# A change to a kernel

A Trainium2 kernel in raw Bass. Each change is traced through the code before it is run; then its result is given, and at the end why.

## The inputs

From the reference program:

~~~python
kernel_name = 'mk_perceiver_d2_seqx_r8_f1fff7'
~~~

The reference program's inputs, by name, type and shape:

~~~text
x: float32 [2, 128, 256]
ctx_2048: float32 [2, 2048, 256]
mask_BxS2_bk0: bool [2, 2048]
L0_attn_A_log: float32 [256, 16]
L0_attn_D: float32 [256]
L0_attn_W_xproj: float32 [288, 256]
L0_ffn_W: float32 [256, 256]
L0_ffn_bias: float32 [256]
L0_ffn_rw1: float32 [64, 256]
L0_ffn_rb1: float32 [64]
L0_ffn_rw2: float32 [32, 64]
L0_ffn_rb2: float32 [32]
L0_ffn_A: float32 [16, 16, 256]
L0_ffn_B: float32 [16, 256, 16]
L0_ffn_gates: float32 [16]
L1_attn_Wq: float32 [256, 2048]
L1_attn_bq: float32 [2048]
L1_attn_Wc: float32 [256, 1]
L1_attn_bc: float32 [1]
L1_attn_Wk: float32 [256, 128]
L1_attn_bk: float32 [128]
L1_attn_Wv: float32 [256, 128]
L1_attn_bv: float32 [128]
L1_attn_Wlk: float32 [256, 2048]
L1_attn_blk: float32 [2048]
L1_attn_Wlv: float32 [256, 2048]
L1_attn_blv: float32 [2048]
L1_attn_qn_w: float32 [128]
L1_attn_kn_w: float32 [128]
L1_attn_sink_k: float32 [16, 128]
L1_attn_sink_v: float32 [16, 128]
L1_attn_Wo: float32 [2048, 256]
L1_attn_bo: float32 [256]
L1_ffn_W1: float32 [8, 256, 512]
L1_ffn_b1: float32 [8, 512]
L1_ffn_W2: float32 [8, 512, 512]
L1_ffn_b2: float32 [8, 512]
L1_ffn_W3: float32 [8, 512, 256]
L1_ffn_b3: float32 [8, 256]
L1_ffn_Wg: float32 [256, 8]
L1_ffn_bg: float32 [8]
~~~

## The kernel

This version passes the check below. Parts that the changes do not touch are left out, as marked.

~~~python
import math
from contextlib import ExitStack
import numpy as np
import concourse.bass as bass
from concourse import mybir
F32 = mybir.dt.float32
F32R = mybir.dt.float32r
BF16 = mybir.dt.bfloat16
U32 = mybir.dt.uint32
U8 = mybir.dt.uint8
ALU = mybir.AluOpType
ACT = mybir.ActivationFunctionType
X_AXIS = mybir.AxisListType.X
P = 128
NB = 2
D = 256
KD = D // P
# ... lines 18 to 21 left out
NHG = H0 // HPG
# ... lines 23 to 30 left out
HIDE = -1.0e30
NS = 16
# ... lines 33 to 36 left out
NH, HD, BLK, NC = 16, 128, 16, 8
SW = P + NC + 1
ROPE = 64
HALF = ROPE // 2
# ... lines 41 to 44 left out
W1, W2, W3 = KD * FF, MF * FF, MF * D
RAW = 4
def view(region, start, words, dtype=F32):
    part = region[:, start:start + words]
    return part if dtype == F32 else part.bitcast(dtype)
def perceiver_program(nc, io, out):
    ctx = ExitStack()
    sems = {}
    with ctx:
        def sb(name, shape, dt=F32):
            return ctx.enter_context(nc.sbuf_tensor(name, shape, dt))
        def S(name):
            if name not in sems:
                sems[name] = ctx.enter_context(nc.semaphore(name))
            return sems[name]
        with nc.sbuf_tensor("reg_a", [P, 16384], F32) as reg_a, nc.sbuf_tensor("reg_b", [P, 26112], F32) as reg_b:
# ... lines 61 to 78 left out
        p3 = [reg_b[:, 16384 + 2048 * b:16384 + 2048 * (b + 1)] for b in range(NB)]
# ... lines 80 to 112 left out
        cb = sb("cb", [P, 5 * P + 2 * NS], BF16)
        identb = cb[:, 0:P]
        hide_q = cb[:, P:2 * P]
        hide_k = cb[:, 2 * P:3 * P]
        hide_s = cb[:, 3 * P:3 * P + SW]
        pick = cb[0:3 * 2 * NS, 5 * P:5 * P + 2 * NS]
# ... lines 119 to 121 left out
        x = [sb(f"x{b}", [P, D]) for b in range(NB)]
        xn = [sb(f"xn{b}", [P, D]) for b in range(NB)]
# ... lines 124 to 129 left out
        tmp = [sb(f"tmp{b}", [P, D]) for b in range(NB)]
        tmp2 = [sb(f"tmpb{b}", [P, D]) for b in range(NB)]
# ... lines 132 to 136 left out
        o_all = [oreg[:, 1024 * b:1024 * (b + 1)].rearrange("p (g u j w) -> p g u j w", g=NHG, u=2, j=HPG)
# ... lines 138 to 147 left out
        o_sb = sb("o_sb", [P, P])
        wx = sb("wx", [P, KD, D + 3 * 2 * NS])
# ... lines 150 to 153 left out
        w_lora = sb("w_lora", [P, KD, 2 * D])
        w_up = oreg[:, 256:768].rearrange("p (k n) -> p k n", k=KD)
        rw1 = oreg[:, 768:896].rearrange("p (k n) -> p k n", k=KD)
        rb1 = sb("rb1", [HID0, 1])
        rw2 = sb("rw2", [HID0, NE0])
        rb2 = sb("rb2", [P, NE0])
        gates = sb("gates", [P, NE0])
        bias0 = reg_b[:, 12288:12544]
        top8 = [sb(f"top8_{b}", [P, 8]) for b in range(NB)]
        idx8 = [sb(f"idx8_{b}", [P, 8], U32) for b in range(NB)]
        idxf = [sb(f"idxf_{b}", [P, 8]) for b in range(NB)]
        logit = [sb(f"logit{b}", [P, NE0]) for b in range(NB)]
        coef = [sb(f"coef{b}", [P, NE0]) for b in range(NB)]
        coef2 = [sb(f"coefb{b}", [P, NE0]) for b in range(NB)]
        small = [sb(f"small{b}", [P, 8]) for b in range(NB)]
# ... lines 169 to 175 stand in the diff
        wq_n = tab[:, 128:256]
        wk_n = tab[:, 256:384]
        ct = {"q": tab[:, 384:448], "k": tab[:, 448:512], "e": tab[:, 512:576]}
        st = {"q": tab[:, 576:640], "k": tab[:, 640:704], "e": tab[:, 704:768]}
        cose = tab[:, 768:832]
        sine = tab[:, 832:896]
        w_n = {"q": wq_n, "k": wk_n, "e": wk_n}
        bias48 = tab[:, 896:1024]
        split48 = view(tab, 1024, 192, BF16).rearrange("p (t d) -> p t d", t=3)
        res48 = tab[:, 1216:1344]
        b_out = tab[:, 1344:1600]
        sinkT = tab[:, 1600:1616]
        w_c = tab[:, 1616:1618]
# ... lines 189 to 204 left out
        ps = ctx.enter_context(nc.psum_tensor("ps", [P, 8, 512], F32))
        score_a = [ps[:, 0:2, :], ps[:, 2:4, :]]
        score_b = [ps[:, 4, :], ps[:, 5, :]]
        def bank(b, i, cols=512):
            return ps[:, 4 * b + i, 0:cols]
        side = ps[:, 6, 256:512]
        def bankb(i):
            return ps[:, i, :].bitcast(BF16)
        block = ctx.enter_context(nc.Block())
        @block.sync
        def _(sp):
# ... lines 216 to 221 left out
            load(cb[:, :], io["cb"], "const_in")
# ... lines 223 to 228 left out
            for g in range(NG):
# ... lines 230 to 233 left out
                for part, at in enumerate(((0, 3, 5), (1, 4), (2,))):
                    sp.wait_ge(S(f"k{part + 1}_done"), (2, 2 + HPG)[b])
                    for t in at:
                        for half in range(2):
                            row = 2 * hg + half
                            sp.dma_start(kS[g % 3][t:QROWS:PARTS, half, :, :],
                                         ks3[b][part][row::2 * NHG, :, :]).then_inc(S(f"kS_in{g % 3}"), 16)
# ... lines 241 to 292 left out
            for j, (name, count) in enumerate((("m3_done", 1), ("hc_done", KD * NB), ("y_ps", 2))):
                sp.wait_ge(S(name), count)
# ... lines 295 to 321 left out
        def _(pool):
# ... lines 323 to 435 left out
        def _(sc):
            steps = [0]
            def link(ins):
                steps[0] += 1
                ins.then_inc(S("act_step"), 1)
                sc.wait_ge(S("act_step"), steps[0])
            def transposed_x(t, b):
                sc.wait_ge(S(f"xT_ps{b}"), t)
                src = side if (t, b) == (1, 0) else bank(b, 0, D)
# ... lines 445 to 470 left out
            def late_query_rows(hg):
# ... lines 472 to 479 left out
            def weigh_masked(b):
                sc.wait_ge(S("e_arg"), b + 1)
                sc.activation(e_val[b][:, :], e_arg[b][:, :], ACT.Exp).then_inc(S("e_val"), 1)
            def copy_z(b):
                sc.wait_ge(S("z_ready"), b + 1)
                sc.copy(dt[b][:, :], (side, bank(1, 1, D))[b]).then_inc(S("z_sb"), 1)
            def softplus_exp(b):
                sc.wait_ge(S("z_abs"), b + 1)
                link(sc.activation(tmp[b][:, :], tmp[b][:, :], ACT.Exp, scale=-1.0))
            def softplus_log(b):
                sc.activation(tmp[b][:, :], tmp[b][:, :], ACT.Ln, bias=1.0).then_inc(S("log_done"), 1)
            def bc_copy(b, i):
                sc.wait_ge(S("bc_ps"), 16 * b + i + 1)
                rows = (2, 4)[b]
                src = side if b == 0 else bank(1, 2 + i % 2)
                sc.copy(bc_row[b][:, rows * i:rows * (i + 1), :], src.rearrange("p (n l) -> p n l", n=rows))\
                    .then_inc(S("bc_sb"), 1)
            def decay_exp(h, half):
                sc.wait_ge(S("dta_done"), h + 1)
                part = decay[0][:, h, 8 * half:8 * half + 8]
                sc.activation(part, part, ACT.Exp).then_inc(S("decay_done"), 1)
            def decay_by_state(h, states):
                sc.wait_ge(S("dtx_done"), NB)
                for n in states:
                    sc.activation(decay[1][:, h, n, :], dt[1][:, P * h:P * (h + 1)], ACT.Exp, scale=ea[:, h, n:n + 1])\
                        .then_inc(S("decay_done"), 1)
            def exp_table():
                sc.activation(small[1][:, 7:8], neg_half, ACT.Exp)
            def hidden_exp(b):
                sc.wait_ge(S("hid_lin"), b + 1)
                sc.activation(tmp2[b][0:HID0, 0:P], tmp[b][0:HID0, 0:P], ACT.Exp, scale=-1.0)\
                    .then_inc(S("hid_exp"), 1)
            def gap_exp(b):
                sc.wait_ge(S("gap_done"), b + 1)
                sc.activation(small[b][:, 1:2], small[b][:, 0:1], ACT.Exp).then_inc(S("gap_exp"), 1)
            def wxaT(b):
                sc.wait_ge(S("wxaT_ps"), b + 1)
# ... lines 517 to 525 stand in the diff
                        bank(b, i).rearrange("p (c q) -> p c q", c=4)).then_inc(S("p3T_sb"), 1)
            def state_rates():
                sc.wait_ge(S("ssm_in"), 32)
                link(sc.activation(ea[:, :, :], a_log[:, :, :], ACT.Exp))
                sc.activation(ea[:, :, :], ea[:, :, :], ACT.Copy, scale=-1.0).then_inc(S("ea_done"), 1)
# ... lines 531 to 539 stand in the diff
            def unnormalised(g):
                sc.wait_ge(S("pv_done"), NCH * (g + 1))
                sc.copy(o_sb[:, :], ps[:, 7, 0:P]).then_inc(S("o_sb"), 1)
            max_rows(0)
            for g in range(NG):
                for c in range(NCH):
                    n = NCH * g + c
                    if g >= 1 and c == 2:
                        unnormalised(g - 1)
                    if g >= 1 and c == 4:
                        sc.wait_ge(S("oT_ready"), g)
                        pb, pg = divmod(g - 1, NHG)
                        sc.copy(o_all[pb][:, pg], ps[:, 6, 0:2 * P].rearrange("p (u j w) -> p u j w", u=2, j=HPG))\
                            .then_inc(S("o_all"), 1)
                    if (g, c) in beside:
                        for step in beside[g, c]:
# ... lines 556 to 561 left out
                    sc.activation(pT[n % 3], score_b[n % 2], ACT.Exp).then_inc(S("exp_done"), 1)
            unnormalised(NG - 1)
            sc.wait_ge(S("oT_ready"), NG)
            sc.copy(o_all[1][:, NHG - 1], ps[:, 6, 0:2 * P].rearrange("p (u j w) -> p u j w", u=2, j=HPG))\
                .then_inc(S("o_all"), 1)
# ... lines 567 to 583 left out
            def block_exp(b):
                sc.wait_ge(S("c_shift"), b + 1)
                sc.activation(ckr[b][0:1, :], ckr[b][0:1, :], ACT.Exp).then_inc(S("c_exp"), 1)
# ... lines 587 to 596 left out
            def weights(n):
# ... lines 598 to 601 left out
                for j in range(HPG):
                    s = ps[:, 4 * b + j // 2, 256 * (j % 2):256 * (j % 2) + SW]
                    scale = rms[b][:, 16 + HPG * g + j:17 + HPG * g + j]
                    sc.activation(pr[b][:, j, :], s[:, 0:P], ACT.Exp, bias=att[b][:, 8 + j:9 + j],
                                  scale=scale, accum_out=att[b][:, 16 + j:17 + j]).then_inc(S("pr_exp"), 1)
                    sc.activation(pc[b][:, j, 0:NC + 1], s[:, P:SW], ACT.Exp, bias=att[b][:, 12 + j:13 + j],
                                  scale=scale, accum_out=att[b][:, 20 + j:21 + j]).then_inc(S("pr_exp"), 1)
            transposed_x(1, 1)
            copy_z(1)
            softplus_exp(1)
            transposed_x(2, 0)
            hidden_exp(0)
            softplus_log(1)
            exp_table()
            gap_exp(0)
            decay_by_state(0, range(0, 8))
            wxaT(0)
            for i in range(4):
# ... lines 620 to 629 stand in the diff
                p3_columns(0, i)
            transposed_x(4, 0)
            block_exp(0)
            projected(0, 0, range(0, 2))
            transposed_x(2, 1)
            projected(0, 0, range(2, 3))
            hidden_exp(1)
            projected(0, 0, range(3, 4))
            projected(0, 1, range(0, 1))
            gap_exp(1)
            projected(0, 1, range(1, 2))
            wxaT(1)
            block_columns(0)
# ... lines 643 to 682 left out
            for b in range(NB):
                sc.wait_ge(S("g_shift"), b + 1)
                sc.activation(comb[b][:, :], logit[b][:, 0:NE], ACT.Exp, accum_out=small[b][:, 2:3])\
                    .then_inc(S("g_exp"), 1)
            def hidden(e, layer):
                for m in range(MF):
                    n = MF * e + m + 1
                    sc.wait_ge(S(f"h{layer + 1}_ps"), n)
                    sc.activation(hid[layer][:, m, :], ps[:, 2 + m, 0:NB * P], ACT.Gelu,
                                  bias=(b1, b2)[layer][:, e, m:m + 1]).then_inc(S(f"h{layer + 1}_sb"), 1)
                    sc.wait_ge(S(f"h{layer + 1}_sb"), n)
                    sc.copy(hid_high[layer][:, m, :], hid[layer][:, m, :]).then_inc(S(f"h{layer + 1}_high"), 1)
            for e in range(NE):
# ... lines 696 to 702 left out
                if e == 0:
                    sc.wait_ge(S("combT_ps"), 1)
                    sc.copy(combT, ps[0:NE, 0, 0:NB * P]).then_inc(S("combT_sb"), 1)
        @block.tensor
        def _(pe):
            def x_to_columns(t, b):
                pe.wait_ge(S(f"xn_done{b}"), t + 1)
                dst = side if (t, b) == (1, 0) else bank(b, 0, D)
# ... lines 711 to 714 left out
            def query_columns(dst, b, h):
                pe.wait_ge(S("q_split"), b + 1)
                return pe.transpose(dst[0:QROWS, :], q_split[b][:, h].rearrange("p t d -> p (d t)"), identb)
# ... lines 718 to 720 left out
            def late_query_columns(hg):
                pe.wait_ge(S("o_all"), 1 + hg // 2)
# ... lines 723 to 726 left out
            def scores_for_max(g, part):
                b, hg = divmod(g, NHG)
                j, quarter = divmod(part, 4)
                m = 8 * g + part // 2
                i = part % 2
                if part == 0:
# ... lines 733 to 740 left out
                else:
                    pe.matmul(score_a[m % 2][:, i, 0:384], q, k[:, 0:384], start=True, stop=True)
                    pe.matmul(score_a[m % 2][:, i, 384:512], q, k[:, 384:512], start=True, stop=False)
                    mm = pe.matmul(score_a[m % 2][:, i, 384:512], identb, hide_q, start=False, stop=True)
                if i == 1:
                    mm.then_inc(S("score_a"), 1)
            def max_to_rows(g):
                b, hg = divmod(g, NHG)
                pe.wait_ge(S("nm_done"), g + 1)
                if g >= 2:
                    pe.wait_ge(S("o_all"), g - 1)
                for j in range(HPG):
                    mm = pe.transpose(bankb(6)[0:2, P * j:P * (j + 1)], nm[b][:, HPG * hg + j, :], identb)
                mm.then_inc(S("nmT_ready"), 1)
            def scores_shifted(g, c):
# ... lines 756 to 763 left out
                for j in range(HPG):
                    cols = score_b[n % 2][:, P * j:P * (j + 1)]
                    if last:
                        pe.matmul(cols, identb, hide_k, start=True, stop=False)
# ... lines 768 to 770 left out
            def values(g, c):
# ... lines 772 to 778 left out
                for j in range(HPG):
                    mm = pe.matmul(ps[VW * j:VW * (j + 1), 7, 0:P], va[g % 2][:, c, j, :], pT[n % 3][:, P * j:P * (j + 1)],
                                   start=c == 0, stop=c == NCH - 1)
                mm.then_inc(S("pv_done"), 1)
            def outputs_to_rows(g):
# ... lines 784 to 786 left out
                pe.transpose(ps[:, 6, 0:P], o_sb[:, :], ident)
                pe.matmul(ps[:, 6, P:2 * P], later, va[g % 2][:, NCH - 1].rearrange("p j w -> p (j w)"),
                          start=True, stop=True).then_inc(S("oT_ready"), 1)
            def step_sizes(b):
                pe.wait_ge(S("ssm_in"), 32)
                pe.wait_ge(S(f"xT_sb{b}"), 1)
                z = (side, bank(1, 1, D))[b]
# ... lines 794 to 798 left out
            def state_maps(b):
                pe.wait_ge(S("z_sb"), b + 1)
                bc = (side[0:96, 0:P], ps[0:96, 5, 256:256 + P])[b]
                for k in range(KD):
                    mm = pe.matmul(bc, wx[:, k, D:D + 3 * 2 * NS], xT[b][:, k, :],
# ... lines 804 to 824 left out
            def lora_products(b):
# ... lines 826 to 830 left out
                for k in range(KD):
                    mm = pe.matmul(bank(b, 2, D), xT[b][:, k, :], w_lora[:, k, D:2 * D], start=k == 0, stop=k == KD - 1)
                mm.then_inc(S("xa_ps"), 1)
            def lora_logits(b):
# ... lines 835 to 837 left out
                for k in range(KD):
                    pe.matmul(bank(b, 1, D), xT[b][:, k, :], w_lora[:, k, 0:D], start=k == 0, stop=False)
# ... lines 840 to 844 left out
            def lora_up(b):
                pe.wait_ge(S("wxaT_sb"), b + 1)
                for k in range(KD):
                    mm = pe.matmul(bank(b, 1, D), tmp2[b][:, k * P:(k + 1) * P], w_up[:, k, :], start=False,
                                   stop=k == KD - 1)
                mm.then_inc(S("lora_ps"), 1)
            def scores3(b, part):
                if part == 0:
                    pe.wait_ge(S("mask_row"), 2)
                    pe.wait_ge(S(f"xT_sb{b}"), 3)
                    pe.wait_ge(S(f"x_done{b}"), 3)
                    pe.wait_ge(S(f"ctxT_in{b}"), 16)
                for i in range(2 * part, 2 * part + 2):
                    for k in range(KD):
                        pe.matmul(bank(b, i), xT[b][:, k, :], ctxT[:, b, k, 512 * i:512 * (i + 1)],
# ... lines 860 to 870 stand in the diff
                    mm.then_inc(S("p3T_ps"), 1)
            def outputs3(b):
                for c in range(NCH):
                    if c % 4 == 0:
                        pe.wait_ge(S("p3T_sb"), 4 * b + c // 4 + 1)
# ... lines 876 to 885 stand in the diff
                beside.setdefault(at, []).append((spread, 0, i))
            read_before_rows = {2: ("qT_sb", 4), 3: ("qT_sb", 6), 5: ("z_sb", 1), 6: ("bc_sb", 7), 7: ("bc_sb", 12)}
            read_before_outputs = {5: ("bc_sb", 9)}
            parts_at = {}
            for nxt in range(1, NG):
                part = 0
                for pair, count in FIRST_AT if nxt == 1 else MAX_AT:
                    g, k = divmod(8 * (nxt - 1) + pair, 8)
                    parts_at.setdefault((g, k), []).extend((nxt, part + i) for i in range(count))
                    part += count
            def side_work(g, c):
                for step in beside.get((g, c), ()):
                    step[0](*step[1:])
            for part in range(16):
                scores_for_max(0, part)
            max_to_rows(0)
            for g in range(NG):
                for k in range(NCH // 2):
# ... lines 904 to 907 left out
                    if k == NCH // 2 - 1 and g + 1 < NG:
                        if g + 1 in read_before_rows:
                            misc_read(*read_before_rows[g + 1])
# ... lines 911 to 917 left out
                    if k == 1 and g >= 1:
                        if g - 1 in read_before_outputs:
                            misc_read(*read_before_outputs[g - 1])
                        outputs_to_rows(g - 1)
                    for nxt, part in parts_at.get((g, k), ()):
                        scores_for_max(nxt, part)
# ... lines 924 to 926 left out
            misc_read("bc_sb", 16)
# ... lines 928 to 974 left out
                pe.wait_ge(S("qkT_sb"), (8, 12)[b])
                pe.transpose(bank(b, 3)[:, 0:NC], ckr[b][:, :], ident[0:NC, 0:NC]).then_inc(S("ckT_ps"), 1)
            def scores4(n):
                g, b = divmod(n, NB)
                if g >= 1:
                    pe.wait_ge(S("pr_exp"), 8 * (n - NB + 1))
                for j in range(HPG):
                    h = HPG * g + j
                    s = ps[:, 4 * b + j // 2, 256 * (j % 2):256 * (j % 2) + SW]
                    pe.matmul(s, qf[b][:, h, :], kf[b][:, h, :], start=True, stop=False)
                    mm = pe.matmul(s, identb, hide_s, start=False, stop=True)
                mm.then_inc(S("s4_ps"), 1)
# ... lines 987 to 1008 stand in the diff
            x_to_columns(4, 0)
            block_scores(0)
            sum_states(1, 1)
            projection(0, 0, range(0, 2))
            x_to_columns(2, 1)
            projection(0, 0, range(2, 3))
            lora_products(1)
            projection(0, 0, range(3, 4))
            block_column(0)
            projection(0, 1, range(0, 1))
            lora_logits(1)
            projection(0, 1, range(1, 2))
# ... lines 1021 to 1026 left out
            x_to_columns(3, 1)
# ... lines 1028 to 1034 left out
            x_to_columns(4, 1)
# ... lines 1036 to 1076 left out
            def attention_out(b, heads):
                for h in heads:
# ... lines 1079 to 1083 left out
                    mm = pe.matmul(bank(b, 0, D), qf[b][:, h, :], w_o[:, h, :], start=h == 0, stop=h == NH - 1)
# ... lines 1085 to 1098 left out
            for b in range(NB):
                pe.wait_ge(S(f"x_done{b}"), 5)
                x_to_columns(5, b)
# ... lines 1102 to 1116 left out
            def hidden1(e):
                w = high[e % 2][0], low[e % 2][0]
                pe.wait_ge(S("w_low"), 3 * e + 1)
                for m in range(MF):
# ... lines 1121 to 1124 left out
                    products(ps[:, 2 + m, 0:NB * P],
                             (([part[:, k, P * m:P * (m + 1)] for part in w], (x_high[:, k, :], x_low[:, k, :]))
                              for k in range(KD))).then_inc(S("h1_ps"), 1)
            def hidden2(e):
# ... lines 1129 to 1131 left out
                for m in range(MF):
                    pe.wait_ge(S("h1_sb"), MF * e + m + 1)
                    products(ps[:, 2 + m, 0:NB * P],
                             (([part[:, k, P * m:P * (m + 1)] for part in w], [part[:, k, :] for part in h])
                              for k in range(MF)), "h1_low", MF * e).then_inc(S("h2_ps"), 1)
            def expert_out(e):
# ... lines 1138 to 1140 left out
                for b in range(NB):
                    if e >= 1:
                        pe.wait_ge(S("eo_added"), NB * (e - 1) + b + 1)
                    products(ps[:, 6 + b, 0:D],
                             (([part[:, k, P * b:P * (b + 1)] for part in h], [part[:, k, :] for part in w])
                              for k in range(MF)), "h2_low", MF * e).then_inc(S("eo_ps"), 1)
            pe.wait_ge(S("x_split"), NB)
            for e in range(NE):
                hidden1(e)
                if e == 1:
                    pe.wait_ge(S("combT_sb"), 1)
                    pe.wait_ge(S("tab_in"), 224)
                    for b in range(NB):
                        mm = pe.matmul(ps[:, b, 0:D], combT[:, P * b:P * (b + 1)], b3, start=True, stop=True)
# ... lines 1155 to 1158 left out
                if e == 0:
                    for b in range(NB):
                        pe.wait_ge(S("comb_done"), b + 1)
                        mm = pe.transpose(ps[0:NE, 0, P * b:P * (b + 1)], comb[b][:, :], ident)
# ... lines 1163 to 1165 left out
        def _(ve):
            steps = [0]
            def link(ins):
                steps[0] += 1
                ins.then_inc(S("dve_step"), 1)
                ve.wait_ge(S("dve_step"), steps[0])
            def ln_stats(t, b):
# ... lines 1173 to 1176 left out
                ve.tensor_scalar(var_eps[b][:, :], mean_var[b][:, 1:2], 1e-5, None, ALU.add)\
                    .then_inc(S(f"ln_var{b}"), 1)
            def ln_apply(t, b):
# ... lines 1180 to 1183 left out
            ln_stats(0, 0)
            ln_apply(0, 0)
# ... lines 1186 to 1195 left out
                ve.tensor_tensor(ks3[b][2][:, 2 * pair:2 * pair + 2, :], ctxK[:, b, 2 * pair:2 * pair + 2, :],
                                 ks3[b][1][:, 2 * pair:2 * pair + 2, :], ALU.subtract).then_inc(S("k3_done"), 1)
            def split_queries(b):
                ve.wait_ge(S(f"xn_done{b}"), 1)
                q = tmp[b][:, :].rearrange("p (h d) -> p h d", h=H0)
                r = tmp2[b][:, :].rearrange("p (h d) -> p h d", h=H0)
                link(ve.tensor_scalar(tmp[b][:, :], xn[b][:, :], 1.0 / math.sqrt(HD0), None, ALU.mult))
                link(ve.tensor_copy(q_split[b][:, :, 0:3, :], q.unsqueeze(2).to_broadcast([P, H0, 3, HD0])))
                link(ve.tensor_tensor(r, q, q_split[b][:, :, 0, :], ALU.subtract))
                link(ve.tensor_copy(q_split[b][:, :, 3:5, :], r.unsqueeze(2).to_broadcast([P, H0, 2, HD0])))
                ve.tensor_tensor(q_split[b][:, :, 5, :], r, q_split[b][:, :, 3, :], ALU.subtract)\
                    .then_inc(S("q_split"), 1)
            def masked_weight(b):
# ... lines 1209 to 1221 stand in the diff
                                      r3.unsqueeze(3).to_broadcast([P, NHG, HPG, HD0]), ALU.mult))
                ve.tensor_tensor(x[b][:, :], x[b][:, :], tmp[b][:, :], ALU.add).then_inc(S(f"x_done{b}"), 1)
            def step_magnitude(b):
                ve.wait_ge(S("z_sb"), b + 1)
                ve.scalar_tensor_tensor(tmp[b][:, :], dt[b][:, :], -1.0, dt[b][:, :], ALU.mult, ALU.max)\
                    .then_inc(S("z_abs"), 1)
            def step_and_input(b):
                ve.wait_ge(S("log_done"), b + 1)
                link(ve.scalar_tensor_tensor(dt[b][:, :], dt[b][:, :], 0.0, tmp[b][:, :], ALU.max, ALU.add))
                ve.wait_ge(S(f"xT_sb{b}"), 1)
                ve.tensor_tensor(tmp[b][:, :].rearrange("p (k l) -> p k l", k=KD),
                                 dt[b][:, :].rearrange("p (k l) -> p k l", k=KD), xT[b], ALU.mult)\
                    .then_inc(S("dtx_done"), 1)
            def split_maps(b):
# ... lines 1236 to 1238 left out
                bc = (side[0:96, 0:P], ps[0:96, 5, 256:256 + P])[b]
# ... lines 1240 to 1252 left out
            def scan(b, h):
# ... lines 1254 to 1256 left out
                link(ve.tensor_tensor_scan(state[b][:, h].rearrange("p n l -> p (n l)"),
                                           decay[b][:, h].rearrange("p n l -> p (n l)"),
                                           state[b][:, h].rearrange("p n l -> p (n l)"), 0.0, ALU.mult, ALU.add))
# ... lines 1260 to 1263 left out
            def add_inputs(b):
# ... lines 1265 to 1268 left out
                link(ve.tensor_tensor(x[b][:, :], x[b][:, :], tmp2[b][:, :], ALU.add))
            def add_states(b):
                ve.wait_ge(S("y_ps"), b + 1)
                ve.tensor_tensor(x[b][:, :], bank(b, 0, D), x[b][:, :], ALU.add)\
                    .then_inc(S(f"x_done{b}"), 1)
            def lora_hidden(b):
                ve.wait_ge(S("lora_in"), 128)
                ve.wait_ge(S("hid_ps"), b + 1)
                ve.tensor_scalar(tmp[b][0:HID0, 0:P], bank(b, 1)[0:HID0, 0:P], rb1[:, :], None, ALU.add)\
                    .then_inc(S("hid_lin"), 1)
                ve.wait_ge(S("hid_exp"), b + 1)
                link(ve.tensor_scalar(tmp2[b][0:HID0, 0:P], tmp2[b][0:HID0, 0:P], 1.0, None, ALU.add))
                link(ve.reciprocal(tmp2[b][0:HID0, 0:P], tmp2[b][0:HID0, 0:P]))
                ve.wait_ge(S("hid_lin"), b + 1)
                ve.tensor_tensor(tmp[b][0:HID0, P:2 * P], tmp[b][0:HID0, 0:P], tmp2[b][0:HID0, 0:P], ALU.mult)\
                    .then_inc(S("hid_sb"), 1)
            def lora_top(b):
                ve.wait_ge(S("logit_ps"), b + 1)
                link(ve.tensor_tensor(logit[b][:, :], bank(b, 3, NE0), rb2[:, :], ALU.add))
                link(ve.tensor_tensor(logit[b][:, :], logit[b][:, :], gates[:, :], ALU.add))
                link(ve.max(top8[b][:, :], logit[b][:, :]))
                ve.tensor_tensor(small[b][:, 0:1], top8[b][:, 1:2], top8[b][:, 0:1], ALU.subtract)\
                    .then_inc(S("gap_done"), 1)
                link(ve.max_index(idx8[b][:, :], top8[b][:, :], logit[b][:, :]))
                link(ve.tensor_copy(idxf[b][:, :], idx8[b][:, :]))
            def lora_weighted(b):
                ve.wait_ge(S("gap_exp"), b + 1)
                link(ve.tensor_scalar(small[b][:, 2:3], small[b][:, 1:2], 1.0, None, ALU.add))
                link(ve.reciprocal(small[b][:, 3:4], small[b][:, 2:3]))
# ... lines 1298 to 1300 left out
                link(ve.tensor_tensor(coef[b][:, :], coef[b][:, :], coef2[b][:, :], ALU.add))
                ve.wait_ge(S("xa_ps"), b + 1)
                ve.tensor_tensor(tmp[b][:, :].rearrange("p (e r) -> p e r", e=NE0),
                                 bank(b, 2, D).rearrange("p (e r) -> p e r", e=NE0),
                                 coef[b][:, :].unsqueeze(2).to_broadcast([P, NE0, RANK]), ALU.mult)\
                    .then_inc(S("wxa_done"), 1)
            def lora_add(b):
                ve.wait_ge(S("mask_in"), 32)
                link(ve.tensor_tensor(x[b][:, :], x[b][:, :], bias0, ALU.add))
                ve.wait_ge(S("lora_ps"), b + 1)
                ve.tensor_tensor(x[b][:, :], bank(b, 1, D), x[b][:, :], ALU.add).then_inc(S(f"x_done{b}"), 1)
            def key_mask():
# ... lines 1313 to 1328 stand in the diff
                link(ve.tensor_copy(split48[0:48, 0, :], bias48[0:48, :]))
                link(ve.tensor_tensor(res48[0:48, :], bias48[0:48, :], split48[0:48, 0, :], ALU.subtract))
                link(ve.tensor_copy(split48[0:48, 1, :], res48[0:48, :]))
                ve.tensor_tensor(split48[0:48, 2, :], res48[0:48, :], split48[0:48, 1, :], ALU.subtract)\
                    .then_inc(S("b48_split"), 1)
            def tables():
                for name, c, s, rows in (("q", cos2, sin2, P), ("k", cos2, sin2, P), ("e", cose, sine, NC)):
                    w = w_n[name]
                    link(ve.tensor_tensor(ct[name][0:rows, :], c[0:rows, :], w[0:rows, 0:ROPE], ALU.mult))
                    link(ve.tensor_tensor(st[name][0:rows, 0:HALF], s[0:rows, 0:HALF], w[0:rows, HALF:ROPE], ALU.mult))
                    link(ve.tensor_tensor(st[name][0:rows, HALF:ROPE], s[0:rows, HALF:ROPE], w[0:rows, 0:HALF], ALU.mult))
            def block_scores(b):
# ... lines 1341 to 1344 left out
                link(ve.tensor_scalar(row, bank(b, 2)[0:1, 0:P], b_c, None, ALU.add))
                link(ve.reduce_max(mxb, row3, X_AXIS))
                ve.tensor_tensor(row3, row3, mxb.unsqueeze(2).to_broadcast([1, NC, BLK]), ALU.subtract)\
                    .then_inc(S("c_shift"), 1)
            def block_softmax(b):
# ... lines 1350 to 1352 left out
                link(ve.reduce_sum(mxb, row3, X_AXIS))
                link(ve.reciprocal(mxb, mxb))
# ... lines 1355 to 1360 left out
            def compressed(b):
                ve.wait_ge(S("ckv_ps"), b + 1)
                ck = ckv[b][:, 0:HD]
                link(ve.tensor_tensor(ckv[b][:, :], bank(b, 3)[0:NC, 0:2 * HD], b_kv, ALU.add))
                link(ve.tensor_tensor(cks[b][:, :], ck, ck, ALU.mult))
                link(ve.reduce_sum(comp[b][0:NC, 38:39], cks[b][:, :], X_AXIS))
                ve.tensor_scalar(comp[b][0:NC, 39:40], comp[b][0:NC, 38:39], 1.0 / HD, 1e-6, ALU.mult, ALU.add)\
# ... lines 1368 to 1374 left out
                ve.tensor_tensor(ckr[b][:, 0:ROPE], ckr[b][:, 0:ROPE], cks[b][:, 0:ROPE], ALU.add)\
                    .then_inc(S("ck_roped"), 1)
            def rope(b, j, src, name, done, meanwhile=()):
                rows = rms[b][:, 32 * j:32 * j + 16]
                ve.wait_ge(S("sq_done"), 2 * b + j + 1)
                link(ve.reduce_sum(rows, squares, X_AXIS))
                ve.tensor_scalar(rows, rows, 1.0 / HD, 1e-6, ALU.mult, ALU.add).then_inc(S("ms_done"), 1)
# ... lines 1382 to 1388 left out
                half = [P, NH, HALF]
                link(ve.tensor_tensor(roped[:, :, 0:ROPE], src[:, :, 0:ROPE], ct[name].unsqueeze(1).to_broadcast(both),
                                      ALU.mult))
                link(ve.tensor_tensor(rot[:, :, 0:HALF], src[:, :, HALF:ROPE],
                                      st[name][:, 0:HALF].unsqueeze(1).to_broadcast(half), ALU.mult))
                link(ve.tensor_tensor(rot[:, :, HALF:ROPE], src[:, :, 0:HALF],
                                      st[name][:, HALF:ROPE].unsqueeze(1).to_broadcast(half), ALU.mult))
# ... lines 1396 to 1400 left out
                last = ve.tensor_tensor(roped[:, :, 0:ROPE], roped[:, :, 0:ROPE], rot[:, :, 0:ROPE], ALU.add)
# ... lines 1402 to 1406 left out
            def rope_q(b):
                rope(b, 0, qf[b], "q", "q_roped")
                link(ve.tensor_scalar(rms[b][:, 16:32], rms[b][:, 16:32], 1.0 / math.sqrt(HD), None, ALU.mult))
            def rope_k(b, meanwhile):
                rope(b, 1, kf[b][:, :, 0:HD], "k", "k_roped", meanwhile)
            def score_max(n):
                g, b = divmod(n, NB)
                scores = ps[:, 4 * b:4 * b + 2, :].rearrange("p i (j s) -> p (i j) s", j=2)
                ve.wait_ge(S("s4_ps"), n + 1)
                link(ve.reduce_max(att[b][:, 0:4], scores[:, :, 0:P], X_AXIS))
                link(ve.reduce_max(att[b][:, 4:8], scores[:, :, P:SW], X_AXIS))
                factor = rms[b][:, 16 + HPG * g:20 + HPG * g].unsqueeze(1).to_broadcast([P, 2, HPG])
# ... lines 1419 to 1427 stand in the diff
            key_part3(0)
            key_part3(1)
            for g in range(NG):
                b, hg = divmod(g, NHG)
                for piece in range(8):
                    m = 8 * g + piece
                    ve.wait_ge(S("score_a"), m + 1)
                    ve.reduce_max(mx[:, piece // 2, piece % 2:piece % 2 + 1],
                                  score_a[m % 2].rearrange("p i k -> p (i k)"), X_AXIS).then_inc(S("max_done"), 1)
                    if (g, piece) in beside:
                        for step in beside[g, piece]:
                            step[0](*step[1:])
                ve.wait_ge(S("max_done"), 8 * g + 8)
                link(ve.tensor_tensor(m4[:, :], mx[:, :, 0], mx[:, :, 1], ALU.max))
                link(ve.tensor_scalar(negm[:, :], m4[:, :], floor0, -1.0, ALU.max, ALU.mult))
                heads = slice(HPG * hg, HPG * (hg + 1))
                link(ve.tensor_copy(nm[b][:, heads, 0], negm[:, :]))
                ve.tensor_tensor(nm[b][:, heads, 1], negm[:, :], nm[b][:, heads, 0], ALU.subtract)\
                    .then_inc(S("nm_done"), 1)
                if g in (3, 7):
                    ve.wait_ge(S("nm_done"), g + 1)
                if (g, 8) in beside:
                    for step in beside[g, 8]:
                        step[0](*step[1:])
            masked_weight(1)
            scan(0, 0)
# ... lines 1454 to 1459 stand in the diff
            ln_apply(1, 1)
            key_mask()
            add_states(0)
            ln_stats(2, 0)
# ... lines 1464 to 1471 stand in the diff
            ln_stats(3, 0)
            bias_parts()
            ln_apply(3, 0)
# ... lines 1475 to 1482 stand in the diff
            tables()
            add3(0)
            ln_stats(4, 0)
            ln_apply(4, 0)
            block_scores(0)
            add_states(1)
# ... lines 1489 to 1504 stand in the diff
            block_map(1)
            rope_q(1)
            compressed(1)
            rope_k(1, [(score_max, 0)])
            def normalise_weights(n):
                b = n % NB
                ve.wait_ge(S("pr_exp"), 8 * (n + 1))
                link(ve.reciprocal(att[b][:, 24:32], att[b][:, 16:24]))
                link(ve.tensor_scalar(att[b][:, 24:32], att[b][:, 24:32], 0.5, None, ALU.mult))
                ve.tensor_tensor(pr[b], pr[b],
                                 att[b][:, 24:28].unsqueeze(2).to_broadcast([P, HPG, P]), ALU.mult)\
                    .then_inc(S("pr_norm"), 1)
# ... lines 1517 to 1536 left out
            for b in range(NB):
                link(ve.tensor_tensor(x[b][:, :], x[b][:, :], b_out, ALU.add))
            mixed(NB * NHG - 1)
            for b in range(NB):
                ve.wait_ge(S("o4_ps"), b + 1)
                ve.tensor_tensor(x[b][:, :], bank(b, 0, D), x[b][:, :], ALU.add).then_inc(S(f"x_done{b}"), 1)
                ln_stats(5, b)
                ln_apply(5, b)
            for b in range(NB):
                half = slice(P * b, P * (b + 1))
                ve.wait_ge(S(f"xT_sb{b}"), 5)
                link(ve.tensor_copy(x_high[:, :, half], xT2[:, :, half]))
                ve.tensor_tensor(x_low[:, :, half], xT2[:, :, half], x_high[:, :, half], ALU.subtract)\
                    .then_inc(S("x_split"), 1)
            for b in range(NB):
                ve.wait_ge(S("g_ps"), b + 1)
                link(ve.tensor_tensor(logit[b][:, 0:NE], bank(b, 1, NE), bg[:, :], ALU.add))
                link(ve.reduce_max(small[b][:, 0:1], logit[b][:, 0:NE], X_AXIS))
# ... lines 1555 to 1558 left out
            def gate_weights(b):
                ve.wait_ge(S("g_exp"), b + 1)
                link(ve.reciprocal(small[b][:, 3:4], small[b][:, 2:3]))
# ... lines 1562 to 1569 left out
                ve.tensor_tensor(comb[b][:, :], coef[b][:, 8:16], coef2[b][:, 0:NE], ALU.add)\
# ... lines 1571 to 1576 left out
            def add_expert(e):
                for b in range(NB):
# ... lines 1579 to 1581 left out
                    ve.scalar_tensor_tensor(x[b][:, :], ps[:, 6 + b, 0:D], comb[b][:, e:e + 1], x[b][:, :],
                                            ALU.mult, ALU.add).then_inc(S("eo_added"), 1)
            for e in range(NE):
# ... lines 1585 to 1591 left out
                if e == 1:
                    for b in range(NB):
                        ve.wait_ge(S("b3_ps"), b + 1)
                        link(ve.tensor_tensor(x[b][:, :], ps[:, b, 0:D], x[b][:, :], ALU.add))
# ... lines 1596 to 1604 left out
def constants():
# ... lines 1606 to 1615 left out
    cb = np.zeros((P, 5 * P + 2 * NS), np.float32)
    cb[0:3 * 2 * NS, 5 * P:] = np.arange(3 * 2 * NS)[:, None] % (2 * NS) == np.arange(2 * NS)[None, :]
    cb[:, 0:P] = np.eye(P)
    cb[:, P:2 * P] = np.where(k > q, HIDE, 0)
    cb[:, 2 * P:3 * P] = np.where(q > k, HIDE, 0)
    cb[:, 3 * P:4 * P] = np.where(k > q, HIDE, 0)
    ends = np.arange(NC) * BLK + BLK - 1
    cb[:, 4 * P:4 * P + NC] = np.where(ends[None, :] > q, HIDE, 0)
# ... lines 1624 to 1628 left out
    return {"cf": cf, "cb": cb.astype(bf16), "ones": np.ones((2, HPG * KEYS), bf16), "cos2": cos2, "sin2": sin2,
            "cose": cos2[ends], "sine": sin2[ends]}
def kernel(**inputs):
# ... lines 1632 to 1635 left out
    arrays = {
# ... lines 1637 to 1639 left out
        "a_log": a["L0_attn_A_log"], "d": a["L0_attn_D"], "wx": T(np.concatenate([a["L0_attn_W_xproj"]] + [a["L0_attn_W_xproj"][D:]] * 2)),
        "w_lora": np.concatenate([T(a["L0_ffn_W"]), T(a["L0_ffn_A"].reshape(NE0 * RANK, D))], 1),
        "w_up": T(a["L0_ffn_B"], (0, 2, 1)).reshape(NE0 * RANK, D),
# ... lines 1643 to 1660 left out
    out = nc.dram_tensor("out", (NB, P, D), F32, kind="ExternalOutput").ap()
    perceiver_program(nc, io, out)
    return run(nc, [arrays], core_ids=[0]).results[0]["out"]
~~~

## The check

Each version is built for the chip and then run in the instruction-level simulator with its race detector on. The run must end, and the outputs must be finite and agree with the reference within bounds. A version can fail by a data race, a semaphore race, a deadlock, NaN or inf, wrong values, a read of memory that it has not written, or a refusal by the build. The simulator fills memory that was never written with NaN and refuses most reads of bytes that still belong to an earlier tile.

## Change 1, to the kernel above

~~~diff
--- before.py
+++ after.py
@@ -169,7 +169,7 @@
         xmask = view(reg_b, 18432, 2048, BF16)
         mask8 = reg_b[0:1, 12544:12544 + NB * KEYS // 4]
         mask_row = xmask[0:1, :]
-        m3 = [sb(f"m3_{b}", [P, 4]) for b in range(NB)]
+        m3 = [sb(f"m3_{b}", [P, 7]) for b in range(NB)]
         tab = qreg
         cos2 = tab[:, 0:64]
         sin2 = tab[:, 64:128]
@@ -517,9 +517,11 @@
                 sc.copy(tmp2[b][:, :], bank(b, 0, D)).then_inc(S("wxaT_sb"), 1)
             def exp3(b):
                 sc.wait_ge(S("m3_done"), b + 1)
-                sc.activation(p3[b].rearrange("p (i k) -> p i k", i=4), ps[:, 4 * b:4 * b + 4, :], ACT.Exp,
-                              bias=m3[b][:, 1:2], scale=1.0 / 16.0, accum_out=m3[b][:, 2:3])\
-                    .then_inc(S("p3_done"), 1)
+                for i in range(2):
+                    sc.activation(p3[b][:, 1024 * i:1024 * (i + 1)].rearrange("p (i k) -> p i k", i=2),
+                                  ps[:, 4 * b + 2 * i:4 * b + 2 * i + 2, :], ACT.Exp,
+                                  bias=m3[b][:, 1:2], scale=1.0 / 16.0, accum_out=m3[b][:, 2 + i:3 + i])\
+                        .then_inc(S("p3_done"), 1)
             def p3_columns(b, i):
                 sc.wait_ge(S("p3T_ps"), 4 * b + i + 1)
                 sc.copy(p3T[b][:, 4 * i:4 * i + 4, :],
@@ -531,9 +533,9 @@
             beside = {(0, 9): [(late_part1, 0)], (0, 11): [(late_part1, 1)], (0, 13): [(late_part1, 2)], (0, 15): [(late_part1, 3)],
                       (1, 7): [(late_part2, 0)], (1, 9): [(late_part2, 1)], (1, 11): [(late_part2, 2)], (1, 13): [(late_part2, 3)],
                       (1, 8): [(late_query_rows, 0)], (1, 14): [(late_query_rows, 1)], (2, 8): [(late_query_rows, 2)],
-                      (2, 13): [(late_query_rows, 3)], (3, 9): [(state_rates,)], (4, 1): [(weigh_masked, 0)], (4, 10): [(transposed_x, 1, 0)],
-                      (4, 12): [(copy_z, 0)], (5, 0): [(softplus_exp, 0)], (5, 1): [(softplus_log, 0)], (6, 4): [(decay_exp, 0, 0)],
-                      (6, 7): [(decay_exp, 0, 1)], (7, 1): [(decay_exp, 1, 0)], (7, 3): [(decay_exp, 1, 1)],
+                      (2, 13): [(late_query_rows, 3)], (3, 9): [(state_rates,)], (4, 1): [(weigh_masked, 0)], (4, 12): [(transposed_x, 1, 0)],
+                      (4, 14): [(copy_z, 0)], (5, 0): [(softplus_exp, 0)], (5, 1): [(softplus_log, 0)], (6, 3): [(decay_exp, 0, 0)],
+                      (6, 7): [(decay_exp, 0, 1)], (6, 10): [(decay_exp, 1, 0)], (6, 13): [(decay_exp, 1, 1)],
                       (7, 9): [(weigh_masked, 1)]}
             for i, (g, c) in enumerate(SPREAD_AT):
                 beside.setdefault((g, c + 1), []).append((bc_copy, 0, i))
@@ -620,10 +622,8 @@
                 bc_copy(1, i)
             transposed_x(3, 0)
             decay_by_state(0, range(8, NS))
-            for i in range(4, 6):
-                bc_copy(1, i)
             decay_by_state(1, range(0, NS))
-            for i in range(6, 8):
+            for i in range(4, 8):
                 bc_copy(1, i)
             exp3(0)
             for i in range(4):
@@ -860,11 +860,10 @@
                                   start=k == 0, stop=False)
                     mm = pe.matmul(bank(b, i), onesb[0:1, :], mask_row[0:1, KEYS * b + 512 * i:KEYS * b + 512 * (i + 1)],
                                    start=False, stop=True)
-                if part == 1:
-                    mm.then_inc(S("s3_ps"), 1)
+                mm.then_inc(S("s3_ps"), 1)
             def p3_to_columns(b):
-                pe.wait_ge(S("p3_done"), b + 1)
                 for i in range(4):
+                    pe.wait_ge(S("p3_done"), 2 * b + i // 2 + 1)
                     for c in range(4):
                         mm = pe.transpose(bank(b, i)[:, P * c:P * (c + 1)],
                                           p3[b][:, P * (4 * i + c):P * (4 * i + c + 1)], ident)
@@ -876,10 +875,14 @@
                     mm = pe.matmul(bank(b, 0, D).rearrange("p (g d) -> p g d", g=NHG), p3T[b][:, c, :], ctxN[:, b, :, c, :],
                                    start=c == 0, stop=c == NCH - 1)
                 mm.then_inc(S("o3_ps"), 1)
+            def keep_busy(i, count):
+                for _ in range(count):
+                    pe.matmul(ps[:, i, 256:512], identb, cb[:, P:3 * P], start=True, stop=True)
             def misc_read(name, count):
                 pe.wait_ge(S(name), count)
             beside = {(1, 6): [(late_query_columns, 0)], (1, 11): [(late_query_columns, 1)], (2, 6): [(late_query_columns, 2)],
-                      (2, 11): [(late_query_columns, 3)], (4, 9): [(misc_read, "o_all", 4), (x_to_columns, 1, 0)], (4, 11): [(step_sizes, 0)],
+                      (2, 11): [(late_query_columns, 3)], (4, 11): [(misc_read, "o_all", 4), (x_to_columns, 1, 0)], (4, 13): [(step_sizes, 0)],
+                      (5, 2): [(keep_busy, 7, 18)],
                       (5, 4): [(misc_read, "o_all", 5), (state_maps, 0)], (6, 4): [(misc_read, "o_all", 6)],
                       (7, 4): [(misc_read, "o_all", 7)]}
             for i, at in enumerate(SPREAD_AT):
@@ -987,22 +990,31 @@
             sum_states(0, 0)
             sum_states(0, 1)
             x_to_columns(1, 1)
+            keep_busy(4, 4)
             step_sizes(1)
+            keep_busy(4, 5)
             x_to_columns(2, 0)
+            keep_busy(4, 6)
             lora_products(0)
             state_maps(1)
+            keep_busy(4, 2)
             lora_logits(0)
+            keep_busy(4, 14)
             lora_columns(0)
+            keep_busy(4, 3)
             lora_up(0)
             for i in range(4):
                 spread(1, i)
+            keep_busy(4, 8)
             x_to_columns(3, 0)
+            keep_busy(4, 4)
             scores3(0, 0)
             for i in range(4, 6):
                 spread(1, i)
             scores3(0, 1)
             for i in range(6, 8):
                 spread(1, i)
+            keep_busy(4, 32)
             p3_to_columns(0)
             outputs3(0)
             sum_states(1, 0)
@@ -1209,13 +1221,15 @@
                 link(ve.tensor_tensor(e_arg[b][:, :], nm[b][:, :, 0], nm[b][:, :, 1], ALU.add))
                 ve.tensor_scalar(e_arg[b][:, :], e_arg[b][:, :], MASKED0, 80.0, ALU.add, ALU.min)\
                     .then_inc(S("e_arg"), 1)
-            def normalise(b):
+            def weigh_outputs(b):
                 ve.wait_ge(S("o_all"), NHG * (b + 1))
                 ve.wait_ge(S("e_val"), b + 1)
                 o, u = o_all[b][:, :, 0], o_all[b][:, :, 1]
                 weight = e_val[b][:, :].rearrange("p (g j) -> p g j", g=NHG).unsqueeze(3).to_broadcast([P, NHG, HPG, VW])
                 link(ve.tensor_tensor(u, u, weight, ALU.mult))
                 link(ve.tensor_tensor(o, o, u, ALU.add))
+            def normalise(b):
+                o = o_all[b][:, :, 0]
                 r3 = rec[b][:, :].rearrange("p (g j) -> p g j", g=NHG)
                 link(ve.reciprocal(r3, o[:, :, :, HD0]))
                 link(ve.tensor_tensor(tmp[b][:, :].rearrange("p (g j d) -> p g j d", g=NHG, j=HPG), o[:, :, :, 0:HD0],
@@ -1313,16 +1327,20 @@
                 ve.wait_ge(S("mask_in"), 32)
                 ve.tensor_scalar(mask_row[0:1, :], mask8.bitcast(U8), 16.0e30, -16.0e30, ALU.mult, ALU.add)\
                     .then_inc(S("mask_row"), 2)
-            def max3(b):
-                ve.wait_ge(S("s3_ps"), b + 1)
-                link(ve.reduce_max(m3[b][:, 0:1], ps[:, 4 * b:4 * b + 4, :].rearrange("p i k -> p (i k)"), X_AXIS))
-                ve.tensor_scalar(m3[b][:, 1:2], m3[b][:, 0:1], -1.0 / 16.0, None, ALU.mult).then_inc(S("m3_done"), 1)
+            def max3(b, half):
+                ve.wait_ge(S("s3_ps"), 2 * b + half + 1)
+                scores = ps[:, 4 * b + 2 * half:4 * b + 2 * half + 2, :]
+                link(ve.reduce_max(m3[b][:, 4 + half:5 + half], scores.rearrange("p i k -> p (i k)"), X_AXIS))
+                if half == 1:
+                    link(ve.tensor_tensor(m3[b][:, 0:1], m3[b][:, 4:5], m3[b][:, 5:6], ALU.max))
+                    ve.tensor_scalar(m3[b][:, 1:2], m3[b][:, 0:1], -1.0 / 16.0, None, ALU.mult).then_inc(S("m3_done"), 1)
             def add3(b):
-                ve.wait_ge(S("p3_done"), b + 1)
-                link(ve.reciprocal(m3[b][:, 3:4], m3[b][:, 2:3]))
-                link(ve.tensor_scalar(m3[b][:, 3:4], m3[b][:, 0:1], -8.0e30, m3[b][:, 3:4], ALU.is_gt, ALU.mult))
+                ve.wait_ge(S("p3_done"), 2 * (b + 1))
+                link(ve.tensor_tensor(m3[b][:, 6:7], m3[b][:, 2:3], m3[b][:, 3:4], ALU.add))
+                link(ve.reciprocal(m3[b][:, 6:7], m3[b][:, 6:7]))
+                link(ve.tensor_scalar(m3[b][:, 6:7], m3[b][:, 0:1], -8.0e30, m3[b][:, 6:7], ALU.is_gt, ALU.mult))
                 ve.wait_ge(S("o3_ps"), b + 1)
-                ve.scalar_tensor_tensor(x[b][:, :], bank(b, 0, D), m3[b][:, 3:4], x[b][:, :], ALU.mult, ALU.add)\
+                ve.scalar_tensor_tensor(x[b][:, :], bank(b, 0, D), m3[b][:, 6:7], x[b][:, :], ALU.mult, ALU.add)\
                     .then_inc(S(f"x_done{b}"), 1)
             def bias_parts():
                 ve.wait_ge(S("tab_in"), 224)
@@ -1419,9 +1437,9 @@
                 ve.scalar_tensor_tensor(att[b][:, 8:16].rearrange("p (u j) -> p u j", u=2),
                                         att[b][:, 0:8].rearrange("p (u j) -> p u j", u=2), -1.0, factor,
                                         ALU.mult, ALU.mult).then_inc(S("nb_done"), 1)
-            beside = {(0, 7): [(ln_stats, 0, 1)], (0, 8): [(ln_apply, 0, 1), (split_queries, 1)], (3, 8): [(masked_weight, 0)], (5, 2): [(normalise, 0)], (5, 3): [(ln_stats, 1, 0)],
-                      (5, 4): [(ln_apply, 1, 0)], (5, 8): [(step_magnitude, 0)], (6, 2): [(step_and_input, 0)],
-                      (6, 3): [(split_maps, 0)]}
+            beside = {(0, 7): [(ln_stats, 0, 1)], (0, 8): [(ln_apply, 0, 1), (split_queries, 1)], (3, 8): [(masked_weight, 0)], (5, 2): [(weigh_outputs, 0)], (5, 3): [(normalise, 0)],
+                      (5, 4): [(ln_stats, 1, 0)], (5, 5): [(ln_apply, 1, 0)], (5, 8): [(step_magnitude, 0)],
+                      (6, 2): [(split_maps, 0)], (6, 3): [(step_and_input, 0)]}
             key_residue(0)
             split_queries(0)
             key_residue(1)
@@ -1454,6 +1472,7 @@
             scan(0, 1)
             read_states(0, 0)
             read_states(0, 1)
+            weigh_outputs(1)
             normalise(1)
             ln_stats(1, 1)
             add_inputs(0)
@@ -1464,8 +1483,8 @@
             ln_apply(2, 0)
             step_magnitude(1)
             lora_hidden(0)
+            lora_top(0)
             step_and_input(1)
-            lora_top(0)
             lora_weighted(0)
             split_maps(1)
             lora_add(0)
@@ -1475,8 +1494,9 @@
             state_input(0)
             scan(1, 0)
             state_input(1)
+            max3(0, 0)
             scan(1, 1)
-            max3(0)
+            max3(0, 1)
             read_states(1, 0)
             read_states(1, 1)
             add_inputs(1)
@@ -1489,16 +1509,17 @@
             ln_stats(2, 1)
             ln_apply(2, 1)
             block_softmax(0)
+            lora_hidden(1)
             block_map(0)
-            lora_hidden(1)
             lora_top(1)
             lora_weighted(1)
             lora_add(1)
             ln_stats(3, 1)
             ln_apply(3, 1)
             rope_q(0)
-            max3(1)
             compressed(0)
+            max3(1, 0)
+            max3(1, 1)
             rope_k(0, [(add3, 1), (ln_stats, 4, 1), (ln_apply, 4, 1)])
             block_scores(1)
             block_softmax(1)
~~~

### Trace

1. The hunks in order.
- `m3` grows from 4 to 7 columns.
- `exp3` becomes two activations on bank pairs, each with its own accumulator column and its own `p3_done` increment.
- ScalarE `beside`: `transposed_x`, `copy_z` and `decay_exp` change places.
- `bc_copy(1, 4..7)` goes after `decay_by_state(1, ...)`.
- `scores3` increments `s3_ps` for both parts, and `p3_to_columns` waits per half.
- New `keep_busy` writes `ps[:, i, 256:512]`. PE `beside` moves two entries and adds `(keep_busy, 7, 18)` at (5, 2).
- The PE tail gains nine `keep_busy(4, n)` calls.
- `normalise` splits off `weigh_outputs`. `max3` takes a half, and `add3` sums two accumulators into column 6.
- VectorE `beside` and tail are reordered: `lora_top(0)`, `lora_hidden(1)`, `compressed(0)`, `max3`.

2. `m3` columns: 0 max, 1 bias, 2 and 3 the two sums, 4 and 5 the half maxima, 6 the factor. `accum_out=m3[b][:, 2 + i:3 + i]` gives 2 and 3; `4 + half:5 + half` gives 4 and 5. The highest index is 6 of 7. Growth is 12 bytes per partition for each b. Nothing overlaps.

3. `s3_ps` counts: scores3(0,0) gives 1, (0,1) gives 2, then batch 1 gives 3 and 4. `max3(b, half)` waits `2 * b + half + 1`: 1, 2, 3, 4. Half 0 of b=0 reads banks 0 and 1 while part 1 writes banks 2 and 3, so no bank is shared. The link after each maximum covers the same-engine read in `ALU.max`.

4. `p3_done` counts: `exp3(0)` gives 1 and 2, `exp3(1)` gives 3 and 4. `p3_to_columns(0)` waits 1, 1, 2, 2 for i = 0..3; for b=1 it waits 3, 3, 4, 4. Can a transpose into bank 0 meet the second activation? That one reads banks 2 and 3, and transposes into those wait for 2. `add3` waits 2 and 4, so both accumulators are complete. The `p3` slices are 0:1024 and 1024:2048, and blocks `4 * i + c` for i=0,1 end at 1024. Consistent.

5. Does moving the work around layer 0 deadlock? PE (4,11) needs `xn_done0` at 2, now from `ln_apply` at VectorE (5,5), which needs `score_a` 46, thus parts 0 to 11 of group 5 issued. Before, PE (4,9) needed parts 0 to 9. PE moved one pair later and VectorE one piece, which is two parts. `MAX_AT` is left out, so the exact count is not provable; no printed line contradicts it. `normalise` at (5,3) follows `weigh_outputs` at (5,2), and `link` closes its read of `o`.

6. `split_maps(0)` and `step_and_input(0)` swap at (6,2) and (6,3). State maps for b=0 are issued at PE (5,4) and the log at ScalarE (5,1). ScalarE `decay_exp(0,0)` at (6,3) still waits `dta_done`. The earlier `decay_exp(1, ...)` calls wait for 2. A count guards each.

7. Tail order. Does `bc_copy(1, 4..7)` after `decay_by_state(1, ...)` close a cycle? The preceding unchanged call already waits `dtx_done` at NB, so the second adds no new dependency. `lora_top(0)` before `step_and_input(1)` needs `logit_ps`; PE gets there through `state_maps(1)`, which waits `z_sb` 2, supplied by `copy_z(1)` earlier. `compressed(0)` and `max3(1, ...)` use banks 3 and 4 to 7, independent of each other. No cycle in printed lines.

8. `keep_busy` operands: `identb` is [128,128] bf16 and `cb[:, P:3 * P]` is [128,256] bf16, loaded by `load(cb...)`. The output is fp32 in one bank, 256 columns. Values are 0 or -1e30, finite. Legal.

9. `keep_busy` contains no wait. Which accesses can be live in its bank? First tail call: `x_to_columns(1, 1)` then `keep_busy(4, 4)` then `step_sizes(1)`. `x_to_columns(1, 1)` has `dst = ... bank(b, 0, D)`, which is `ps[:, 4, 0:256]`. ScalarE runs `transposed_x(1, 1)`: it waits `xT_ps1` for 1 and reads `src = bank(1, 0, D)`, again bank 4. The four matmuls write `ps[:, 4, 256:512]`, all partitions, with no wait between.

10. Is that read ordered before or after the matmuls? The first PE wait on the copy is `pe.wait_ge(S(f"xT_sb{b}"), 1)` in `step_sizes(1)`, after the four matmuls. The copy's start is released by the transpose, before them. So PE writes and ScalarE reads of bank 4 are unordered. The columns are disjoint, but the Trainium skill's PSUM page says a TensorE write and a ScalarE read in one bank and quadrant collide even at disjoint columns. The other code respects this: `misc_read("o_all", 4)` precedes `x_to_columns(1, 0)` into `side`, though `o_all` copies read columns 0:256 of bank 6 and `side` is 256:512.

11. Later calls on bank 4: after `step_sizes(1)` has waited `xT_sb1`, the copy is complete. `state_maps(1)` and z use bank 5, batch 0 uses banks 0 to 3, and `spread(1, i)` uses banks 6 and 7. These calls, up to `keep_busy(4, 32)`, meet no printed reader of bank 4.

12. `(keep_busy, 7, 18)` at (5, 2): bank 7 holds the value sums in columns 0:128, and ScalarE reads `ps[:, 7, 0:P]` in `unnormalised(4)` just before exp (5, 2), after `pv_done` 80. The wait on `o_sb` for `values(5, 0)` or `outputs_to_rows(4)` is in left-out lines, as is the place of `side_work`. If keep_busy precedes that wait it meets the copy in bank 7. If it follows `values(5, 0)`, its `start=True` clears the bank's written bits and the next product overwrites the sum. Only the slot after the `o_sb` wait and before `values(5, 0)` is clean, and the print does not show it. This stays an open risk.

13. Weighing: the counts for `s3_ps`, `p3_done` and the `m3` columns hold, and no deadlock shows. The bank 4 pair of step 10 rests wholly on printed lines: four unguarded matmuls beside a ScalarE copy that the same transpose released. Bank 7 is a possible second fault. The forecast is a PSUM bank conflict, with the doubt that disjoint columns might be accepted by the detector.

Verdict before the run: it fails with a data race (chance of passing: 36 in 100).

### Result

The version failed with a data race.

~~~text
PsumBankConflict: PSUM bank conflict (core 0): PE WRITE(ps) and the earlier Activation READ(ps) both use PSUM bank 7, partitions 0-31, and nothing orders them: the earlier instruction is Activation instruction #122 and engine PE is only synchronized with Activation instructions through #119.
Prior Instruction I-788 : ACT TensorCopy wait:S[pv_done]>=80 out=[dt.float32@o_sb_set:[[128, 128], [1, 128]]] in=[dt.float32@ps_set+3584:[[4096, 128], [1, 128]]]  update:S[o_sb]++1
Current Instruction I-2795 :  PE Matmult out=[dt.float32@ps_set+3840:[[4096, 128], [1, 256]]] in=[dt.bfloat16@cb_set+128:[[672, 128], [1, 256]], dt.bfloat16@cb_set:[[672, 128], [1, 128]]] start_tensor_calc=True stop_tensor_calc=True tile_size=(128, 128) tile_position=(0, 0) 
~~~

## Trying a fix

The message settles what step 12 left open. `unnormalised(4)` waits `pv_done` 80 and reads bank 7 at offset 3584; `(keep_busy, 7, 18)` writes the same bank at 3840 while PE knows Activation only through #119, not copy #122. Disjoint columns do not help. The added (5, 2) entry lacks a wait for that copy's fifth `o_sb`. The copy ran before this matmul, so waiting there needs nothing later from PE. A wait inside `outputs_to_rows(4)` would come too late. Step 10's bank 4 pair is the same slip: `keep_busy(4, 4)` needs `xT_sb1` at 1 first, which `step_sizes(1)` waits for only afterwards.

~~~diff
--- before.py
+++ after.py
@@ -883,5 +883,5 @@
             beside = {(1, 6): [(late_query_columns, 0)], (1, 11): [(late_query_columns, 1)], (2, 6): [(late_query_columns, 2)],
                       (2, 11): [(late_query_columns, 3)], (4, 11): [(misc_read, "o_all", 4), (x_to_columns, 1, 0)], (4, 13): [(step_sizes, 0)],
-                      (5, 2): [(keep_busy, 7, 18)],
+                      (5, 2): [(misc_read, "o_sb", 5), (keep_busy, 7, 18)],
                       (5, 4): [(misc_read, "o_all", 5), (state_maps, 0)], (6, 4): [(misc_read, "o_all", 6)],
                       (7, 4): [(misc_read, "o_all", 7)]}
@@ -991,4 +991,5 @@
             sum_states(0, 1)
             x_to_columns(1, 1)
+            misc_read("xT_sb1", 1)
             keep_busy(4, 4)
             step_sizes(1)
~~~

Both reads now finish before PE writes their banks. The fifth `o_sb` increment depends only on work already issued, and the `xT_sb1` count is the one `step_sizes(1)` takes next, so neither wait should deadlock. No value sum is open in bank 7 there, since `values(5, 0)` would itself have needed that copy. The remaining risk is a second fault in the reordered tail, whose waits are partly left out; passing is the likelier outcome. Chance of passing: 77 in 100.

The patched version passed the check.

The pass confirms that a PE wait on `o_sb` at 5 closes the reported pair without deadlock in the simulator; the patched version was not run on a chip. The patch cures the fault and keeps all the filler calls. It gives up the overlap of eighteen matmuls with the `o_sb` copy, and of four with the `transposed_x(1, 1)` copy. The need for the bank 4 hunk is not proven, since no run tested it alone. That no value sum is open in bank 7 at the added call rests on a wait for the copy in `values(5, 0)`, which stands in left-out lines; the pass agrees with it.

## Why change 1 failed

The deciding rule comes from the Trainium skill's PSUM page: a TensorE write and a ScalarE read in one bank and quadrant must be ordered, even at disjoint columns. Before the change, the `beside` entries printed for the PE put nothing into bank 7 between the last value product of group 4 and the next PE wait on the `o_sb` copy, so the copy had the bank to itself.

On a chip, overlap would raise `PSUM_COLLISION` and could corrupt the read, by that page. Not run.

The trace in hindsight. The outcome was forecast with the wrong pair in front; the mechanism was right. Step 12 named the reported pair, and step 10 supplied the rule.

Step 13 is false where it ranks them: "Bank 7 is a possible second fault". It is the fault reported, in group 5, ahead of the tail where the bank 4 calls stand. Step 13's doubt about disjoint columns is settled too: the checker refuses them.

Step 12 rested on the left-out place of `side_work`. The run settles that the matmuls came without a wait on the copy, and the patched version supplies one.

The bank 4 pair of step 10 was never reported by a run, because the first failure came earlier; it is likely real. Step 13 is false where it says that this pair "rests wholly on printed lines": the transposes in `x_to_columns` and the copy in `transposed_x` stand in left-out lines. Step 5's deadlock doubt is settled for the simulator by the patched version, which keeps that order.

To carry over. When filler matmuls without waits are added, list every ScalarE and VectorE access, read or write, that can meet them in the same PSUM bank and quadrants, and find the wait that orders each before or after them; unused columns of the bank give no protection.
